# Feed-forward phase rescheduled: vector-engine quantisation order, scalar-engine row loop, and tensor-engine order of transposes, down and gate/up matmuls

A Trainium2 kernel in raw Bass, reviewed for correctness before it was run.

## The reference

~~~python
import numpy as np
import jax
import jax.numpy as jnp
def _softmax(x, axis=-1):
    return jax.nn.softmax(x, axis=axis)
def _gelu(x):
    return jax.nn.gelu(x, approximate=True)
def _silu(x):
    return jax.nn.silu(x)
def _sigmoid(x):
    return jax.nn.sigmoid(x)
def _layernorm(x, axis=-1, eps=1e-05):
    m = jnp.mean(x, axis=axis, keepdims=True)
    v = jnp.var(x, axis=axis, keepdims=True)
    return (x - m) / jnp.sqrt(v + eps)
def _scatter_add(tgt, idx, src, axis=0):
    return tgt.at[idx].add(src)
def _segment_sum(src, seg, n):
    return jax.ops.segment_sum(src, seg, n)
kernel_name = 'mk_seq_preln_d1_jaxref_r8_5138e8'
def setup_inputs(seed: int=0):
    np.random.seed(seed)
    _w = jnp.asarray
    def _L0_attn_setup():
        import jax, jax.numpy as jnp
        import numpy as np
        D_MODEL = 128
        NUM_HEADS = 16
        D_H = D_MODEL // NUM_HEADS
        BATCH, SEQ = (4, 256)
        key = jax.random.key(seed)
        kx, kq, kk, kv, ko = jax.random.split(key, 5)
        sigma = (2.0 / (D_MODEL + D_MODEL)) ** 0.5
        def trunc(k):
            return jax.random.truncated_normal(k, -3.0, 3.0, (D_MODEL, D_MODEL), dtype=jnp.float32) * sigma
        return {'x': jax.random.normal(kx, (BATCH, SEQ, D_MODEL), dtype=jnp.float32), 'Wq': trunc(kq), 'Wk': trunc(kk), 'Wv': trunc(kv), 'Wo': trunc(ko)}
    _L0_attn_in = _L0_attn_setup()
    def _L0_ffn_setup():
        import jax, jax.numpy as jnp
        import numpy as np
        BLOCK = 16
        _GRID = jnp.array([0.0, 0.5, 1.0, 1.5, 2.0, 3.0, 4.0, 6.0], dtype=jnp.float32)
        _MID = jnp.array([0.25, 0.75, 1.25, 1.75, 2.5, 3.5, 5.0], dtype=jnp.float32)
        def fp4_quant_dequant(x):
            shape = x.shape
            xb = x.reshape(shape[:-1] + (shape[-1] // BLOCK, BLOCK))
            scale = jnp.max(jnp.abs(xb), axis=-1, keepdims=True) / 6.0
            scale = jnp.maximum(scale, jnp.float32(1e-12))
            xn = xb / scale
            idx = jnp.searchsorted(_MID, jnp.abs(xn))
            q = _GRID[idx] * jnp.sign(xn) * scale
            return q.reshape(shape)
        def fp4_linear(x, w):
            xq = fp4_quant_dequant(x)
            wq = fp4_quant_dequant(w)
            return jnp.einsum('bsk,nk->bsn', xq, wq)
        key = jax.random.key(seed)
        k1, k2, k3, k4 = jax.random.split(key, 4)
        H, I = (128, 352)
        x = jax.random.normal(k1, (4, 512, H), dtype=jnp.float32)
        w_gate = jax.random.normal(k2, (I, H), dtype=jnp.float32) * 0.02
        w_up = jax.random.normal(k3, (I, H), dtype=jnp.float32) * 0.02
        w_down = jax.random.normal(k4, (H, I), dtype=jnp.float32) * 0.02
        return {'x': x, 'w_gate': w_gate, 'w_up': w_up, 'w_down': w_down}
    _L0_ffn_in = _L0_ffn_setup()
    _d = {'L0_attn_x': _L0_attn_in['x'], 'L0_attn_Wq': _L0_attn_in['Wq'], 'L0_attn_Wk': _L0_attn_in['Wk'], 'L0_attn_Wv': _L0_attn_in['Wv'], 'L0_attn_Wo': _L0_attn_in['Wo'], 'L0_ffn_w_gate': _L0_ffn_in['w_gate'], 'L0_ffn_w_up': _L0_ffn_in['w_up'], 'L0_ffn_w_down': _L0_ffn_in['w_down']}
    _x0 = _d['L0_attn_x']
    _d['L0_attn_x'] = jax.random.normal(jax.random.fold_in(jax.random.key(seed), 1), (8, 512, 128), dtype=_x0.dtype)
    del _x0
    return _d
def reference(L0_attn_x, L0_attn_Wq, L0_attn_Wk, L0_attn_Wv, L0_attn_Wo, L0_ffn_w_gate, L0_ffn_w_up, L0_ffn_w_down):
    def _L0_attn_ref(x, Wq, Wk, Wv, Wo):
        import jax, jax.numpy as jnp
        import numpy as np
        D_MODEL = 128
        NUM_HEADS = 16
        D_H = D_MODEL // NUM_HEADS
        BATCH, SEQ = (4, 256)
        B, S, D = x.shape
        H, Dh = (NUM_HEADS, D_H)
        q = jnp.einsum('oi,bsi->bso', Wq, x)
        k = jnp.einsum('oi,bsi->bso', Wk, x)
        v = jnp.einsum('oi,bsi->bso', Wv, x)
        q = q.reshape(B, S, H, Dh).transpose(0, 2, 1, 3)
        k = k.reshape(B, S, H, Dh).transpose(0, 2, 1, 3)
        v = v.reshape(B, S, H, Dh).transpose(0, 2, 1, 3)
        scale = 1.0 / jnp.sqrt(jnp.asarray(Dh, dtype=x.dtype))
        score = jnp.einsum('bhnd,bhmd->bhnm', q, k) * scale
        causal = jnp.tril(jnp.ones((S, S), dtype=bool))
        score = jnp.where(causal, score, -jnp.inf)
        attn = jax.nn.softmax(score, axis=-1)
        out = jnp.einsum('bhnm,bhmd->bhnd', attn, v)
        out = out.transpose(0, 2, 1, 3).reshape(B, S, D)
        return jnp.einsum('oi,bsi->bso', Wo, out)
    def _L0_ffn_ref(x, w_gate, w_up, w_down):
        import jax, jax.numpy as jnp
        import numpy as np
        BLOCK = 16
        _GRID = jnp.array([0.0, 0.5, 1.0, 1.5, 2.0, 3.0, 4.0, 6.0], dtype=jnp.float32)
        _MID = jnp.array([0.25, 0.75, 1.25, 1.75, 2.5, 3.5, 5.0], dtype=jnp.float32)
        def fp4_quant_dequant(x):
            shape = x.shape
            xb = x.reshape(shape[:-1] + (shape[-1] // BLOCK, BLOCK))
            scale = jnp.max(jnp.abs(xb), axis=-1, keepdims=True) / 6.0
            scale = jnp.maximum(scale, jnp.float32(1e-12))
            xn = xb / scale
            idx = jnp.searchsorted(_MID, jnp.abs(xn))
            q = _GRID[idx] * jnp.sign(xn) * scale
            return q.reshape(shape)
        def fp4_linear(x, w):
            xq = fp4_quant_dequant(x)
            wq = fp4_quant_dequant(w)
            return jnp.einsum('bsk,nk->bsn', xq, wq)
        gate = fp4_linear(x, w_gate)
        y = fp4_linear(x, w_up)
        h = jax.nn.silu(gate) * y
        return fp4_linear(h, w_down)
    x = L0_attn_x
    x = x + _L0_attn_ref(_layernorm(x, axis=-1), L0_attn_Wq, L0_attn_Wk, L0_attn_Wv, L0_attn_Wo)
    x = x + _L0_ffn_ref(_layernorm(x, axis=-1), L0_ffn_w_gate, L0_ffn_w_up, L0_ffn_w_down)
    return x
_drawn_inputs = setup_inputs
def setup_inputs(seed=0):
    import zlib
    import numpy as np
    out = dict(_drawn_inputs(seed))
    spreads = {}
    factors = {'L0_ffn_w_gate': 5.744, 'L0_ffn_w_up': 5.587, 'L0_ffn_w_down': 5.616}
    for name, (base, spread) in spreads.items():
        noise = np.random.default_rng([zlib.crc32(name.encode()), seed]).standard_normal(out[name].shape)
        drawn = base * np.exp(spread * noise) if base else spread * noise
        out[name] = jnp.asarray(drawn.astype(out[name].dtype))
    for name, factor in factors.items():
        out[name] = (out[name] * factor).astype(out[name].dtype)
    return out
~~~

## The kernel before

This version passed the check below.

Parts that the change does not touch are left out, as marked.

~~~python
from contextlib import ExitStack
import concourse.bass as bass
from concourse import mybir
ALU = mybir.AluOpType
ACT = mybir.ActivationFunctionType
AX = mybir.AxisListType.X
F32 = mybir.dt.float32
BF16 = mybir.dt.bfloat16
I32 = mybir.dt.int32
P = 128
B = 8
S = 512
D = 128
H = 16
DH = D // H
NT = S // P
G = 4
NG = H // G
SCALE = float(DH) ** -0.5
EPS = 1e-5
MASKED = -1e30
TWO_ONES = 0x3F803F80
PAIRS = ((0, 1), (0, 0), (0, 2), (1, 0), (1, 1), (2, 0))
NR = DH * len(PAIRS)
NZ = 96
NS_ROWS = NZ + 2
SU = 11
TU = 10
RING = 3
F = 352
BLK = 16
FT = 3
FR = F - (FT - 1) * P
MAGIC = 1.5 * 2.0 ** 22
NUDGE = 1.0 + 2.0 ** -22
TINY = 1e-12
def slot_order(g, first, last):
    ahead = not (last and g >= NG - 2)
    behind = not (first and g == 0)
    m = {0: ["V", "xT", "Qp", "Kp", None, "Qm"], 1: ["A3T", "A3W", None, None, "Km", None]}.get(g, [None] * 6)
# ... lines 41 to 55 left out
    for step, k in order:
        if step is None:
            continue
        if step in ("FS", "FN", "FQ", "FX"):
            out.append((step, k))
            continue
        if step in ("S", "split") and not ahead:
            continue
        if step == "sh" and last and g == NG - 1:
# ... lines 65 to 67 left out
        if step in ("A3T", "A3W") and first:
            continue
        if (step in ("LN1", "LNr") and g != 2) or (step == "LN2" and g != 3):
            continue
        if step in ("LN1", "LNr", "LN2", "xT", "Qp", "Kp", "Qm", "Km") and last:
# ... lines 73 to 77 left out
SHARED = ("sh", "V", "xT", "Qp", "Kp", "A3T", "A3W", "Wg", "Wu", "Wd")
def shared_list(first, last):
    return [(g, s) for g in range(NG) for s, _ in slot_order(g, first, last) if s in SHARED]
SHARED_BEFORE = 4
SHARED_FIRST = shared_list(True, False)
SHARED_MID = shared_list(False, False)
SHARED_LAST = shared_list(False, True)
def shared_no(b, g, step):
    if isinstance(b, int) and b == 0:
        return SHARED_BEFORE + SHARED_FIRST.index((g, step)) + 1
    start = SHARED_BEFORE + len(SHARED_FIRST)
    if isinstance(b, int) and b >= B:
        done = start + (B - 2) * len(SHARED_MID) + len(SHARED_LAST)
        return done + ["A3T", "A3W"].index(step) + 1
    steps = SHARED_LAST if isinstance(b, int) and b == B - 1 else SHARED_MID
    return (b - 1) * len(SHARED_MID) + (start + steps.index((g, step)) + 1)
def part_rows(side, part):
    c = [i for i, pair in enumerate(PAIRS) if pair[side] == part]
    step = c[1] - c[0] if len(c) > 1 else 1
    assert c == list(range(c[0], c[-1] + 1, step))
    return c[0], len(c), step
# ... lines 99 to 114 left out
T_UNITS = [[(0, a)] for a in range(G)] + [[(1, a), (3, a)] for a in range(G)] + \
          [[(2, a), (2, a + 1)] for a in (0, 2)]
PV_LAST = 2
MASK_NO = {0: 1, 1: 2, 3: 3, 2: 4}
def layer(nc, x, w_attn, w_gate, w_up, w_down, out, scratch):
    ctx = ExitStack()
    with ctx:
        def sb(name, shape, dt=F32):
            return ctx.enter_context(nc.sbuf_tensor(name, shape, dt))
        def pb(name, shape, dt=F32):
            return ctx.enter_context(nc.psum_tensor(name, shape, dt))
        def sem(name):
            return ctx.enter_context(nc.semaphore(name))
# ... lines 128 to 170 left out
        NH = NT * F
# ... lines 172 to 199 left out
        out_v = out.rearrange("b (t p) d -> p b t d", p=P)
        def rows(engine, body):
            body(0, True, False)
            with engine.Fori(1, B - 1) as b:
                body(b, False, False)
            body(B - 1, False, True)
        def wait_apart(engine, semaphore, value, passed):
            engine.wait_ge(semaphore, value)
            if not isinstance(value, int):
                engine.sem_inc(passed, 1)
        def bits(ap):
# ... lines 211 to 215 left out
        def quantise_step(eng, i, src, n, am, sc, iv, v, c, t, dst):
            k = n // BLK
            am, sc, iv = am[:, 0:k], sc[:, 0:k], iv[:, 0:k]
            if i == 0:
                return eng.tensor_reduce(am, blocks(src), AX, ALU.max, apply_absolute_value=True)
            if i == 1:
                return eng.tensor_scalar(sc, am, 1.0 / 6.0, TINY, ALU.mult, ALU.max)
# ... lines 223 to 245 left out
        HARGS = (hh[:, :], NH, amax, scl, inv, hv, hc, ht, hq[:, :])
        XARGS = (xn[:, :, :].rearrange("p t d -> p (t d)"), S, amaxx, sclx, invx, xv, xc, xt_, xq[:, :])
# ... lines 248 to 255 left out
        def x_norm(act, nb):
            act.wait_ge(f_rstd, nb + 1)
            if not (isinstance(nb, int) and nb == 0):
                wait_apart(act, x_quant, nb * 7 - 2, passed_act)
            for t in range(NT):
# ... lines 261 to 263 left out
        def x_step(dve, nb, i):
            if i == 0:
                dve.wait_ge(f_norm, nb + 1)
            else:
                dve.wait_ge(x_quant, nb * 7 + i)
            quantise_step(nc.vector, i, *XARGS).then_inc(x_quant, 1)
        def x_scaled(dve, nb):
            dve.wait_ge(x_rounding, nb * 2 + 2)
            if not (isinstance(nb, int) and nb == 0):
                dve.wait_ge(xqT_full, nb)
            quantise_step(nc.vector, 9, *XARGS).then_inc(xq_ready, 1)
# ... lines 275 to 288 left out
        ATTENTION_USES = shared_no(B, 0, "A3W")
        def turned_x(act, nb):
            act.wait_ge(xqT_full, nb + 1)
            if not (isinstance(nb, int) and nb == 0):
                act.wait_ge(gate_full, nb * NT)
            nc.scalar.activation(xqT[:, :], sh[:, :], ACT.Copy).then_inc(xqT_ready, 1)
        def turn_x(pe, nb):
            pe.wait_ge(xq_ready, nb + 1)
            pe.wait_ge(shared_drained, ATTENTION_USES - (2 if isinstance(nb, int) and nb == 0 else 0))
            if not (isinstance(nb, int) and nb == 0):
                wait_apart(pe, xqT_ready, nb, passed_pe)
            for t in range(NT):
                last = nc.tensor.transpose(sh[:, t * P:(t + 1) * P], xq[:, t * P:(t + 1) * P], ident[:, :])
            last.then_inc(xqT_full, 1)
        def gate_up(pe, b, tiles, first):
            pe.wait_ge(xqT_ready, b + 1)
            for t in tiles:
                if not (first and t < 2):
                    pe.wait_ge(h_done, b * NT + (t - 1))
                nc.tensor.matmul(gate_bank[t % 2][:, 0:F], xqT[:, t * P:(t + 1) * P], wgT[:, :], start=True, stop=True)
                nc.tensor.matmul(up_bank[t % 2][:, 0:F], xqT[:, t * P:(t + 1) * P], wuT[:, :], start=True, stop=True)\
                    .then_inc(gate_full, 1)
        FIRST_STACK = 16 * 2 * len(PAIRS)
        def parts_free(engine, nb, stored, n, passed):
            if isinstance(nb, int):
                if nb == 1:
                    engine.wait_ge(first_stack, FIRST_STACK)
            else:
                wait_apart(engine, stored, (nb - 1) * n, passed)
        def sync_attention(sp):
# ... lines 319 to 353 left out
            sp.dma_start(qk[NZ:NS_ROWS, 0, 0:G, :], shrow[:, :]).then_inc(shift_loaded[0], 16)
            def body(b, first, last):
                for g in range(NG):
                    if g == 0:
# ... lines 358 to 360 left out
                    elif not last:
                        wait_apart(sp, st_full, b * (NG * TU) + TU * g, passed_sync)
                        load_stack(b + 1, g - 1)
                    if (g != 1 or last) and not (last and g == NG - 1):
                        load_shift(b, g)
                    if g == 0 and not last:
                        for side in range(2):
                            for part in range(3):
                                if (side, part) == (1, 1):
                                    load_shift(b, 1)
                                store_part(b + 1, side, part)
            rows(sp, body)
        def pool_attention(pool):
            nc.gpsimd.memset(ident[:, :], 0.0).then_inc(consts, 1)
# ... lines 375 to 403 left out
            def keep_causal(g, j, b):
                if j == 2:
                    v = pt[:, g % 2, 8:10, :].rearrange("p k (e n) -> p (k e) n", e=2)[:, :, 0:P]
                else:
                    bank, col = t_place(j, 0)
                    v = pt[:, g % 2, bank:bank + G, col:col + P]
                nc.gpsimd.affine_select(out=v, in_=v, compare_op=ALU.is_ge, fill=0.0, base=0,
                                        pattern=[[0, G], [1, P]], channel_multiplier=-1).then_inc(mask_done, 1)
            def body(b, first, last):
                for g in range(NG):
                    for step, k in slot_order(g, first, last):
# ... lines 415 to 426 left out
                        elif step == "FQ" and k == 0:
                            round_x(pool, k)
            rows(pool, body)
        def scalar_attention(act):
            def hi(nb, side, no):
# ... lines 432 to 446 left out
            drain(shrow[:, :], shb[0:2 * G, 0:S], 4)
            def body(b, first, last):
                for g in range(NG):
                    for step, k in slot_order(g, first, last):
# ... lines 451 to 461 left out
                        elif step == "V":
                            if not first:
                                act.wait_ge(pv_done, b * NG)
                            else:
                                act.wait_ge(zeroed, 3)
                            drain(vaug[:, :, :, 0:DH], sh[:, :].rearrange("p (t h d) -> p t h d", t=NT, h=H),
# ... lines 468 to 486 left out
                        elif step == "Wd":
                            act.wait_ge(shared_full, shared_no(b, g, step))
                            nc.scalar.activation(wdT[:, 0:FT - 1, :].rearrange("p t d -> p (t d)"), sh[:, 0:(FT - 1) * P], ACT.Copy)
                            nc.scalar.activation(wdT[0:FR, FT - 1, :], sh[0:FR, (FT - 1) * P:FT * P], ACT.Copy)\
                                .then_inc(shared_drained, 1)
            rows(act, body)
            act.wait_ge(pv_done, B * NG)
            nc.scalar.activation(ots[:, :], ot[:, :], ACT.Copy).then_inc(ot_drained, 1)
            turned_x(act, 0)
            drain(onT[:, :], sh[:, :], shared_no(B, 0, "A3T"))
        def vector_attention(dve):
# ... lines 498 to 514 left out
            def remainder(nb, side):
                dve.wait_ge(hi_ready, 2 * nb + 1 + side)
                if not (isinstance(nb, int) and nb == 0):
                    dve.wait_ge(lo_ready, 2 * nb)
                nc.vector.tensor_tensor(rest[:, side, :], sh[:, :], parts[:, side, 0, :], ALU.subtract).then_inc(rest_ready, 1)
                dve.wait_ge(rest_ready, 2 * nb + 1 + side)
                dve.sem_inc(shared_drained, 1)
            def reduce_unit(slot, u, bank):
                i, a, k = s_unit(u)
                n0 = slot * SU
                if u == 0 and not (isinstance(slot, int) and slot == 0):
                    dve.wait_ge(shift_ready, slot)
                dve.wait_ge(sm_full, n0 + (u + 1))
                w = P * (i + 1)
                nc.vector.tensor_reduce(nmax[:, i, a:a + k], sm[bank][:, 0:k * w].rearrange("p (k n) -> p k n", k=k),
                                        AX, ALU.max, negate=True).then_inc(sm_reduced, 1)
            def split_shift(slot):
                dve.wait_ge(sm_reduced, slot * SU + SU)
# ... lines 533 to 548 left out
            def quantise_weights(i):
                NW = 2 * FT * P + F
                if i == 0:
                    dve.wait_ge(fw_loaded, 16 * (2 * FT + 1))
                else:
                    dve.wait_ge(w_quant, i)
                quantise_step(nc.vector, i, wraw[:, :], NW, amax, scl, inv, wtmp[:, 0, :], wtmp[:, 1, :], wtmp[:, 2, :],
# ... lines 556 to 571 left out
            for s0 in range(2):
# ... lines 573 to 576 left out
                split_shift(s0)
            def body(b, first, last):
                for g in range(NG):
                    for step, k in slot_order(g, first, last):
# ... lines 581 to 602 left out
                            x_stats(dve, k)
                        elif step == "FQ":
                            if k == 0:
                                for i in range(7):
                                    x_step(dve, k, i)
                        elif step == "FX":
                            x_scaled(dve, k)
                        elif step == "A3W":
                            add_x(b - 1, shared_no(b, g, "A3W"))
            rows(dve, body)
            normalise(NG - 1, B * NG - 1)
            for i in range(7):
                x_step(dve, 1, i)
            add_x(B - 1, shared_no(B, 0, "A3W"))
        def tensor_attention(pe):
            def claim(no):
                if not (isinstance(no, int) and no == 1):
                    pe.wait_ge(shared_drained, no - 1)
            def transpose_x(nb, no):
                pe.wait_ge(xn_ready, nb + 1)
                claim(no)
                for t in range(NT):
                    last = nc.tensor.transpose(sh[:, t * P:(t + 1) * P], xn[:, t, :], ident[:, :])
                last.then_inc(shared_full, 1)
            def project(side, no):
                claim(no)
                nc.tensor.matmul(sh[:, :], wa[:, side, :], xnT[:, :], start=True, stop=True).then_inc(shared_full, 1)
            def project_v(no):
                claim(no)
                for t in range(NT):
                    last = nc.tensor.matmul(sh[:, t * P:(t + 1) * P], xnT[:, t * P:(t + 1) * P], wa[:, 2, :],
                                            start=True, stop=True)
                last.then_inc(shared_full, 1)
            def max_unit(g, u, bank):
                i, a0, k = s_unit(u)
                w = P * (i + 1)
                for a in range(a0, a0 + k):
                    h = G * g + a
                    o = sm[bank][:, (a - a0) * w:(a - a0 + 1) * w]
                    nc.tensor.matmul(o, qk[0:NZ, 0, h, P * i:P * i + P], qk[0:NZ, 1, h, 0:w], start=True, stop=False)
                    last = nc.tensor.matmul(o[:, w - P:w], identb[:, :], maskb[:, :], start=False, stop=True)
                last.then_inc(sm_full, 1)
            def exp_unit(g, u, b, first):
                n = TU * g + u
                if n >= RING:
                    pe.wait_ge(exp_done, b * (NG * TU) + (n - RING + 1))
                elif n == 0 and not first:
                    pe.wait_ge(exp_done, b * (NG * TU))
                for j, a in T_UNITS[u]:
                    bank, col = t_place(j, a)
                    w = S - P * j
                    h = G * g + a
                    o = st[n % RING][:, col:col + w]
                    last = nc.tensor.matmul(o, qk[0:NS_ROWS, 1, h, P * j:P * j + P], qk[0:NS_ROWS, 0, h, P * j:S],
                                            start=True, stop=True)
                last.then_inc(st_full, 1)
            def weigh_v(g, j, b):
                pe.wait_ge(mask_done, b * (NG * NT) + (NT * g + MASK_NO[j]))
                for a in range(G):
                    bank, col = t_place(j, a)
                    w = S - P * j
                    last = nc.tensor.matmul(ot[32 * a:32 * a + 32, P * j:S], vaug[:, j, G * g + a, :],
                                            pt[:, g % 2, bank, col:col + w], start=(j == 0), stop=(j == PV_LAST),
                                            skip_group_check=True)
                if j == PV_LAST:
                    last.then_inc(pv_done, 1)
            def transpose_o(slot):
                pe.wait_ge(ot_drained, slot + 1)
                for t in range(NT):
                    last = nc.tensor.transpose(ot[:, t * P:(t + 1) * P], ots[:, t * P:(t + 1) * P], ident[:, :])
                last.then_inc(ot_turned, 1)
            def transpose_on(nb, no):
                pe.wait_ge(on_ready, nb * NG + NG)
                claim(no)
                for t in range(NT):
                    last = nc.tensor.transpose(sh[:, t * P:(t + 1) * P], on[:, t, :], ident[:, :])
                last.then_inc(shared_full, 1)
            def project_o(no):
                claim(no)
                for t in range(NT):
                    last = nc.tensor.matmul(sh[:, t * P:(t + 1) * P], onT[:, t * P:(t + 1) * P], wa[:, 3, :],
                                            start=True, stop=True)
                last.then_inc(shared_full, 1)
            def turn_weights(step, no):
                pe.wait_ge(w_quant, 10)
                claim(no)
                at = {"Wg": 0, "Wu": FT * P, "Wd": 2 * FT * P}[step]
                for t in range(FT):
                    n = min(P, F - t * P)
                    if step == "Wd":
                        last = nc.tensor.transpose(sh[0:n, t * P:t * P + P], wraw[:, at + t * P:at + t * P + n], ident[:, :])
                    else:
                        last = nc.tensor.transpose(sh[:, t * P:t * P + n], wraw[0:n, at + t * P:at + t * P + P],
                                                   ident[0:n, 0:n])
                last.then_inc(shared_full, 1)
            def transpose_shift(slot, no):
                pe.wait_ge(shift_ready, slot + 1)
                claim(no)
                for t in range(NT):
                    last = nc.tensor.transpose(shb[0:2 * G, t * P:(t + 1) * P],
                                               shift[:, t, :, :].rearrange("p r a -> p (r a)"), identb[:, :])
                last.then_inc(shared_full, 1)
            pe.wait_ge(consts, 7)
            pe.wait_ge(w_loaded, 16)
            transpose_x(0, 1)
            project(0, 2)
            project(1, 3)
            for s0 in range(2):
                pe.wait_ge(first_stack, FIRST_STACK)
                for u in range(SU):
                    n = s0 * SU + u
                    if n >= RING:
                        pe.wait_ge(sm_reduced, n - RING + 1)
                    max_unit(s0, u, n % RING)
                if s0 == 0:
                    transpose_shift(0, 4)
            def body(b, first, last):
                for g in range(NG):
                    for step, k in slot_order(g, first, last):
                        if step == "T":
                            if k == 0:
                                pe.wait_ge(shift_loaded[g], b * 16 + 16)
                            exp_unit(g, k, b, first)
                        elif step == "sh":
                            transpose_shift(b * NG + (g + 1), shared_no(b, g, "sh"))
                        elif step == "S":
                            ga = (g + 2) % NG
                            if k == 0 and not (first and g < 2):
                                pe.wait_ge(stack_loaded[ga], b * 16 + (0 if g < 2 else 16))
                            n = SU * g + k
                            if n < RING:
                                n = {0: RING - 1 if first else RING - 2, 1: RING - 1}.get(n)
                            if n is not None:
                                pe.wait_ge(sm_reduced, b * (NG * SU) + (2 * SU + n - RING + 1))
                            max_unit(ga, k, (SU * g + k) % RING)
                        elif step == "PV":
                            if k == 0 and not (first and g == 0):
                                pe.wait_ge(on_ready, b * NG + g)
                            if k == 0 and g == 0:
                                pe.wait_ge(shared_drained, shared_no(b, g, "V"))
                            weigh_v(g, k, b)
                        elif step == "V":
                            project_v(shared_no(b, g, "V"))
                        elif step == "turn":
                            transpose_o(b * NG + (g - 1))
                        elif step == "xT":
                            transpose_x(b + 1, shared_no(b, g, "xT"))
                        elif step == "Qp":
                            project(0, shared_no(b, g, "Qp"))
                        elif step == "Kp":
                            project(1, shared_no(b, g, "Kp"))
                        elif step == "A3T":
                            transpose_on(b - 1, shared_no(b, g, "A3T"))
                        elif step == "A3W":
                            project_o(shared_no(b, g, "A3W"))
                        elif step in ("Wg", "Wu", "Wd"):
                            turn_weights(step, shared_no(b, g, step))
            rows(pe, body)
            pe.wait_ge(exp_done, B * NG * TU)
            pe.wait_ge(sm_reduced, B * NG * SU)
            transpose_o(B * NG - 1)
            turn_x(pe, 0)
            pe.wait_ge(xqT_ready, 1)
            transpose_on(B - 1, shared_no(B, 0, "A3T"))
            gate_up(pe, 0, (0, 1), True)
            project_o(shared_no(B, 0, "A3W"))
            gate_up(pe, 0, (2, 3), True)
        def vector_ffn(dve):
            def h_step(b, i):
                if i:
                    dve.wait_ge(h_quant, b * 7 + i)
                quantise_step(nc.vector, i, *HARGS).then_inc(h_quant, 1)
            def h_scaled(b):
                dve.wait_ge(h_rounding, b * 2 + 2)
                if not (isinstance(b, int) and b == 0):
                    dve.wait_ge(hqT_full, b * NT)
                quantise_step(nc.vector, 9, *HARGS).then_inc(hq_ready, 1)
            def multiply(b, t):
                dve.wait_ge(silu_done, b * NT + (t + 1))
                nc.vector.tensor_tensor(hh[:, F * t:F * t + F], sg[:, t % 2, :], up_bank[t % 2][:, 0:F],
                                        ALU.mult).then_inc(h_done, 1)
            def body(b, first, last):
                def x(*steps):
                    if not (first or last):
                        for i in steps:
                            x_step(dve, b + 1, i)
                def h(*steps):
                    for i in steps:
                        h_step(b, i)
                multiply(b, 0)
                multiply(b, 1)
                x(0, 1, 2, 3)
                multiply(b, 2)
                x(4)
                multiply(b, 3)
                x(5, 6)
                if not last:
                    x_stats(dve, b + 2)
                dve.wait_ge(h_done, b * NT + NT)
                h(0)
                if first:
                    x_scaled(dve, 1)
                else:
                    h_scaled(b - 1)
                    dve.wait_ge(hq_ready, b)
                h(1, 2, 3)
                if not (first or last):
                    x_scaled(dve, b + 1)
                h(4, 5, 6)
            rows(dve, body)
            h_scaled(B - 1)
        def pool_ffn(pool):
            def round_h(b):
                pool.wait_ge(h_quant, b * 7 + 7)
                quantise_step(nc.gpsimd, 7, *HARGS).then_inc(h_rounding, 1)
                pool.wait_ge(h_rounding, b * 2 + 1)
                quantise_step(nc.gpsimd, 8, *HARGS).then_inc(h_rounding, 1)
            def body(b, first, last):
                if not last:
                    round_x(pool, b + 1)
                    x_rstd(pool, b + 2)
                round_h(b)
            rows(pool, body)
        def scalar_ffn(act):
            def turned_h(b, tiles):
                for t in tiles:
                    act.wait_ge(hqT_full, b * NT + (t + 1))
                    nc.scalar.activation(hqT[:, t % 2, 0:(FT - 1) * P], h_bank[t % 2][:, 0:(FT - 1) * P], ACT.Copy)
                    nc.scalar.activation(hqT[0:FR, t % 2, (FT - 1) * P:], h_bank[t % 2][0:FR, (FT - 1) * P:FT * P], ACT.Copy)\
                        .then_inc(hqT_ready, 1)
            def silu(b, tiles, first):
                for t in tiles:
                    act.wait_ge(gate_full, b * NT + (t + 1))
                    if not (first and t < 2):
                        act.wait_ge(h_done, b * NT + (t - 1))
                    nc.scalar.activation(sg[:, t % 2, :], gate_bank[t % 2][:, 0:F], ACT.Silu).then_inc(silu_done, 1)
            def finish(b):
                act.wait_ge(down_full, b + 1)
                nc.scalar.activation(xs[:, bass.ds(NT * b, NT), :], ot[:, :].rearrange("p (t d) -> p t d", t=NT),
                                     ACT.Copy).then_inc(y_done, 1)
            def body(b, first, last):
                silu(b, (0, 1), first)
                if not (isinstance(b, int) and b < 2):
                    finish(b - 2)
                silu(b, (2, 3), first)
                if not first:
                    turned_h(b - 1, range(3))
                if not last:
                    turned_x(act, b + 1)
                    x_norm(act, b + 2)
                if not first:
                    turned_h(b - 1, (3,))
            body(0, True, False)
            body(1, False, False)
            with act.Fori(2, B - 1) as b:
                body(b, False, False)
            body(B - 1, False, True)
            finish(B - 2)
            turned_h(B - 1, range(NT))
            finish(B - 1)
        def tensor_ffn(pe):
            def down_row(b, first, ahead):
                if not first:
                    pe.wait_ge(y_done, b)
                nc.tensor.matmul(ot[:, :], ident[:, :], xs[:, bass.ds(NT * b, NT), :].rearrange("p t d -> p (t d)"),
                                 start=True, stop=False, skip_group_check=True)
                pe.wait_ge(hq_ready, b + 1)
                def turn_h(t):
                    if not (first and t < 2):
                        pe.wait_ge(hqT_ready, b * NT + (t - 1))
                    for f in range(FT):
                        n = min(P, F - f * P)
                        last = nc.tensor.transpose(h_bank[t % 2][0:n, f * P:(f + 1) * P], hq[:, F * t + f * P:F * t + f * P + n],
                                                   ident[:, :])
                    last.then_inc(hqT_full, 1)
                def down(t):
                    pe.wait_ge(hqT_ready, b * NT + (t + 1))
                    for f in range(FT):
                        n = min(P, F - f * P)
                        last = nc.tensor.matmul(ot[:, t * P:(t + 1) * P], hqT[0:n, t % 2, f * P:(f + 1) * P], wdT[0:n, f, :],
                                                start=False, stop=(t == NT - 1 and f == FT - 1), skip_group_check=True)
                    if t == NT - 1:
                        last.then_inc(down_full, 1)
                turn_h(0)
                for t in range(NT):
                    if t + 1 < NT:
                        if t == 2 and ahead:
                            turn_x(pe, b + 2)
                        turn_h(t + 1)
                    if t >= 2 and ahead:
                        gate_up(pe, b + 2, (t - 2,), False)
                    down(t)
            turn_x(pe, 1)
            gate_up(pe, 1, (0, 1), False)
            gate_up(pe, 1, (2, 3), False)
            down_row(0, True, True)
            with pe.Fori(2, B - 1) as b:
                gate_up(pe, b, (2, 3), False)
                down_row(b - 1, False, True)
            gate_up(pe, B - 1, (2, 3), False)
            down_row(B - 2, False, False)
            down_row(B - 1, False, False)
        def sync_ffn(sp):
            def store(b):
                wait_apart(sp, y_done, b + 1, passed_sync)
                sp.dma_start(out_v[:, b, :, :], xs[:, bass.ds(NT * b, NT), :]).then_inc(stored, 16)
            store(0)
            with sp.Fori(1, B) as b:
                store(b)
            sp.wait_ge(stored, 16 * B)
        @block.sync
        def _(sp):
            sync_attention(sp)
            sync_ffn(sp)
        @block.gpsimd
        def _(pool):
            pool_attention(pool)
            pool_ffn(pool)
        @block.scalar
        def _(act):
            scalar_attention(act)
            scalar_ffn(act)
        @block.vector
        def _(dve):
            vector_attention(dve)
            vector_ffn(dve)
        @block.tensor
        def _(pe):
            tensor_attention(pe)
            tensor_ffn(pe)
def kernel(**inputs):
    import numpy as _np
    import concourse.bacc as _bacc
    from concourse import mybir as _mybir
    from concourse.bass_utils import run_bass_kernel_spmd as _run
    def turned(name, by_width):
        w = _np.asarray(inputs[name]).T
        return w.reshape(D, H, DH).transpose(0, 2, 1).reshape(D, D) if by_width else w
    w_attn = _np.stack([turned("L0_attn_Wq", True), turned("L0_attn_Wk", True),
                        turned("L0_attn_Wv", False), turned("L0_attn_Wo", False)], axis=1)
    arrays = {"x": inputs["L0_attn_x"], "w_attn": w_attn, "w_gate": inputs["L0_ffn_w_gate"],
              "w_up": inputs["L0_ffn_w_up"], "w_down": inputs["L0_ffn_w_down"]}
    arrays = {k: _np.ascontiguousarray(a) for k, a in arrays.items()}
    nc = _bacc.Bacc("TRN2", target_bir_lowering=False, num_devices=1)
    aps = {k: nc.dram_tensor(k, a.shape, _mybir.dt.from_np(a.dtype), kind="ExternalInput").ap() for k, a in arrays.items()}
    out = nc.dram_tensor("out", (B, S, D), _mybir.dt.float32, kind="ExternalOutput").ap()
    scratch = nc.dram_tensor("stack_rows", (B, 2, len(PAIRS), D, S), _mybir.dt.bfloat16, kind="Internal").ap()
    layer(nc, aps["x"], aps["w_attn"], aps["w_gate"], aps["w_up"], aps["w_down"], out, scratch)
    r = _run(nc, [arrays], core_ids=[0])
    return r.results[0]["out"]
~~~

## The change

The change tightens the software pipeline of the feed-forward rows. The vector engine scales the next row's quantised input right after the previous row's hidden tensor, so the tensor engine can transpose it earlier. The tensor engine transposes two hidden tiles up front, turns the next row's input, and places gate/up matmuls between the down matmuls. The scalar engine starts the next row's first two SiLU tiles inside the current row and finishes the previous row at the end of each trip, so one `rows` loop replaces the peeled one.

~~~diff
--- before.py
+++ after.py
@@ -799,17 +799,14 @@
                 if not last:
                     x_stats(dve, b + 2)
                 dve.wait_ge(h_done, b * NT + NT)
                 h(0)
-                if first:
-                    x_scaled(dve, 1)
-                else:
+                if not first:
                     h_scaled(b - 1)
+                if not last:
+                    x_scaled(dve, b + 1)
                     dve.wait_ge(hq_ready, b)
-                h(1, 2, 3)
-                if not (first or last):
-                    x_scaled(dve, b + 1)
-                h(4, 5, 6)
+                h(1, 2, 3, 4, 5, 6)
             rows(dve, body)
             h_scaled(B - 1)
         def pool_ffn(pool):
             def round_h(b):
@@ -840,25 +837,24 @@
                 act.wait_ge(down_full, b + 1)
                 nc.scalar.activation(xs[:, bass.ds(NT * b, NT), :], ot[:, :].rearrange("p (t d) -> p t d", t=NT),
                                      ACT.Copy).then_inc(y_done, 1)
             def body(b, first, last):
-                silu(b, (0, 1), first)
-                if not (isinstance(b, int) and b < 2):
-                    finish(b - 2)
                 silu(b, (2, 3), first)
                 if not first:
-                    turned_h(b - 1, range(3))
+                    turned_h(b - 1, (0, 1))
                 if not last:
                     turned_x(act, b + 1)
                     x_norm(act, b + 2)
+                    silu(b + 1, (0,), False)
+                if not first:
+                    turned_h(b - 1, (2,))
+                if not last:
+                    silu(b + 1, (1,), False)
                 if not first:
                     turned_h(b - 1, (3,))
-            body(0, True, False)
-            body(1, False, False)
-            with act.Fori(2, B - 1) as b:
-                body(b, False, False)
-            body(B - 1, False, True)
-            finish(B - 2)
+                    finish(b - 1)
+            silu(0, (0, 1), True)
+            rows(act, body)
             turned_h(B - 1, range(NT))
             finish(B - 1)
         def tensor_ffn(pe):
             def down_row(b, first, ahead):
@@ -883,16 +879,17 @@
                                                 start=False, stop=(t == NT - 1 and f == FT - 1), skip_group_check=True)
                     if t == NT - 1:
                         last.then_inc(down_full, 1)
                 turn_h(0)
+                turn_h(1)
+                if ahead:
+                    turn_x(pe, b + 2)
                 for t in range(NT):
-                    if t + 1 < NT:
-                        if t == 2 and ahead:
-                            turn_x(pe, b + 2)
-                        turn_h(t + 1)
-                    if t >= 2 and ahead:
-                        gate_up(pe, b + 2, (t - 2,), False)
                     down(t)
+                    if t < 2:
+                        if ahead:
+                            gate_up(pe, b + 2, (t,), False)
+                        turn_h(t + 2)
             turn_x(pe, 1)
             gate_up(pe, 1, (0, 1), False)
             gate_up(pe, 1, (2, 3), False)
             down_row(0, True, True)
~~~

## The check

The check is the build for the chip, then a run in the instruction-level simulator with its race detector on. The run must end, and the outputs must be finite and agree with the reference within bounds. The ways it can end:

A. it passes
B. a data race: two accesses to the same memory (SBUF, PSUM or DRAM) that nothing orders, a PSUM bank conflict among them
C. a semaphore race: a wait that different increments can meet, or an increment or clear that is not ordered with a wait and can change what the wait sees
D. deadlock or hang: instructions wait on each other for ever, whether the build finds the cycle, the simulator stops, or the run times out
E. NaN or inf turns up in an output or on the way
F. wrong values: finite, but they differ from the reference by more than the check allows
G. a read of memory that was never written or still holds another tile's data, or an access out of bounds
H. the build refuses the kernel: no space, an operand or instruction that the hardware rules do not allow, or a check of the builder such as low-precision accumulation
I. the chip stops the program with an error

## The review, before the run

**Scalar against tensor order.** SiLU tiles still run in order: (0,0), (0,1), then (b,2), (b,3), (b+1,0), (b+1,1). `silu_done` and `gate_full` therefore keep their numbering. In trip 1, ACT drains `turned_h(0,(0,1))` and then runs `turned_x(2)`, which needs `xqT_full` ≥ 3. PE reaches `turn_x(2)` right after `turn_h(1)`. `silu(2,(0,))` needs `gate_full` ≥ 9, which follows `down(0)` (`hqT_ready` ≥ 1). `turned_h(0,(2,))`, `silu(2,(1,))`, `turned_h(0,(3,))` and `finish(0)` match PE's remaining order. No cycle found.

**Ends of the loops.** The last `ahead` row is `down_row(5)`, which supplies `gate_up(7,(0,1))` for ACT's trip 6. `down_row(6)` needs `y_done` ≥ 6, given by `finish(5)` in trip 6. `down_row(7)` needs 7, given by `finish(6)` in trip 7. `x_norm(8)` was already issued before the change.

**`h_bank` and `hqT`.** `turn_h(t)` waits `hqT_ready` ≥ 4b+t-1, so tile t-2 has been drained. `hqT[t%2]` is rewritten only after `turn_h(t)`, which PE issues after `down(t-2)`: `turn_h(2)` follows `down(0)` and `turn_h(3)` follows `down(1)`. Safe.

**`sh`, `xq`, `xqT`.** `turn_x(nb)` waits `xqT_ready` ≥ nb. `turned_x(nb)` waits `gate_full` ≥ 4nb. `x_scaled(nb)` waits `xqT_full` ≥ nb. Safe.

**`gate_bank`, `up_bank`, `sg`.** They are still guarded by `h_done` ≥ 4b+t-1. Safe.

**`ot`, `xs`.** `finish(b-1)` waits `down_full` ≥ b, and the next row's start matmul waits `y_done` ≥ b. Safe.

**Pool.** `h_scaled(b-1)` waits `h_rounding` ≥ 2b before the steps that overwrite `hv`, `hc`, `ht`. Safe.

**First vector trip.** `dve.wait_ge(hq_ready, 0)` is vacuous and harmless.

**Vector scale buffer: the least trusted place.** `HARGS` carries one `scl`. Step 1 writes it (`eng.tensor_scalar(sc, am, 1.0 / 6.0, TINY, ...)`). Step 9, in `h_scaled`, must multiply the rounded values by that scale; its body is not shown, but its name and the arguments say so.

The order in a trip is `h(0)` of row b, `h_scaled(b-1)`, then `h(1...)` of row b. So `h_scaled(b-1)` reads row b-1's `scl`, and the next hidden step overwrites it.

`dve.wait_ge(hq_ready, b)` orders the two. It used to sit in the `else` of `if first`, so it ran on trips 1 to 7. It now sits under `if not last`, so it runs on trips 0 to 6 and is missing on trip 7, where `h_scaled(6)` does run.

On trip 7 the sequence is:
- `h(0)` brings `h_quant` to 50.
- `h_scaled(6)` streams 1408 elements per partition, reads the 88 scales and increments only `hq_ready`.
- `h_step(7, 1)` waits `h_quant` ≥ 50, which `h(0)` met before `h_scaled(6)` was issued, then writes all 88 scales.

`x_scaled` is skipped on that trip, so nothing stands between them. The first wait that implies `h_scaled(6)` has finished is the one before step 2, which is too late.

Both accesses are on one engine, so the question is whether program order counts. The Trainium skill's VectorE page says the drain between vector operations is no data-visibility fence, though its measurements are of read-after-write. The kernel treats write-after-read on this engine as needing a wait: `reduce_unit` waits `shift_ready` before rewriting `nmax`, which `split_shift` appears to read. The old unconditional `hq_ready` wait had no visible job but `scl`. Values would probably still be right under in-order execution; the detector is what should object.

**Numerics.** Arithmetic and accumulation order are unchanged.

Chances: A 20%, B 68%, C 3%, D 3%, E 1%, F 2%, G 1%, H 2%, I 0%.

Forecast: B.

## The result

The version failed with a data race.

~~~text
RaceCondition: Single-core race (core 0)
WRITE(scl) without proper synchronization with prior op READ(scl) which is DVE instruction #849, but this WRITE is only synchronized with DVE instructions through #848.
Prior Instruction I-2234 : DVE TensorTensor wait:S[hqT_full]>=24 out=[dt.float32@hq_set:[[1408, 128], [1, 1408]]] in=[dt.float32@pt_set:[[10240, 128], [1, 1408]], dt.float32@scl_set:[[88, 128], [1, 88], [0, 16]]] op=AluOpType.mult  update:S[hq_ready]++1
Current Instruction I-2236 : DVE TensorScalarPtr wait:S[h_quant]>=50 out=[dt.float32@scl_set:[[88, 128], [1, 88]]] in=[dt.float32@amax_set:[[88, 128], [1, 88]], 0.16666666666666666, 0.000000000001] op0=AluOpType.mult reverse0=False op1=AluOpType.max reverse1=False apply_transpose=False is_tensor_scalar_addr=False is_scalar_tensor_tensor=False is_tensor_tensor_scan=False negate_second_output=False  update:S[h_quant]++1
~~~

## The repair

A later version passed the same check. Against the failing version:

~~~diff
--- before.py
+++ after.py
@@ -798,18 +798,19 @@
                 x(5, 6)
                 if not last:
                     x_stats(dve, b + 2)
                 dve.wait_ge(h_done, b * NT + NT)
                 h(0)
                 if not first:
                     h_scaled(b - 1)
                 if not last:
                     x_scaled(dve, b + 1)
+                if not first:
                     dve.wait_ge(hq_ready, b)
                 h(1, 2, 3, 4, 5, 6)
             rows(dve, body)
             h_scaled(B - 1)
         def pool_ffn(pool):
             def round_h(b):
                 pool.wait_ge(h_quant, b * 7 + 7)
                 quantise_step(nc.gpsimd, 7, *HARGS).then_inc(h_rounding, 1)
                 pool.wait_ge(h_rounding, b * 2 + 1)
~~~

## Why

The fault is the guard around one wait in `vector_ffn`. The changed body reads `if not first: h_scaled(b - 1)`, then `if not last:` with both `x_scaled(dve, b + 1)` and `dve.wait_ge(hq_ready, b)` under it.

The wait belongs to `h_scaled`, which runs on trips 1 to 7. The guard now belongs to `x_scaled`, which runs on trips 0 to 6. Before the change the wait sat in the `else` of `if first`, so it ran on trips 1 to 7. After it, trip 0 has a wait for 0 that does nothing, and trip 7 has no wait.

The buffer at stake is `scl`. `HARGS` passes one `scl` for every row. Step 1 writes it, and step 9, the multiply in `h_scaled`, reads it. A trip issues `h(0)` of row b, then `h_scaled(b - 1)`, then step 1 of row b. So the scales of row b-1 are read just before row b overwrites them.

The tool message matches trip 7 by its wait values:
- The prior instruction waits `hqT_full` ≥ 24. That is `dve.wait_ge(hqT_full, b * NT)` for row 6, so it is `h_scaled(6)`. It reads the 88 scales, each repeated 16 times, and updates only `hq_ready`.
- The current instruction waits `h_quant` ≥ 50. That is `b * 7 + i` with b = 7 and i = 1. Rows 0 to 6 give 49 increments and `h(0)` of row 7 gives the fiftieth.

The fiftieth increment comes from an instruction issued before `h_scaled(6)`. Meeting that wait therefore says nothing about the multiply. This is what the tool means by "only synchronized with DVE instructions through #848" while the read is #849.

Trips 1 to 6 keep the wait. `x_scaled` stands before it there, but it uses `sclx` and plays no part in the conflict over `scl`.

The repair adds `if not first:` in front of `dve.wait_ge(hq_ready, b)` and leaves `x_scaled` under `if not last`. Trip 7 now waits for `hq_ready` ≥ 7. `hq_ready` rises once per `h_scaled`, and `h_scaled(0)` to `h_scaled(6)` make seven, so the wait can pass only when the last of these has finished reading. That is a real ordering edge from the read to the write, not a way around the checker. Dropping the empty wait from trip 0 has no effect.

The repair shown is that one line. The new order in `scalar_ffn` and `down_row`, and the merged `h(1, 2, 3, 4, 5, 6)`, stay as they were, and the later version passed. They have nothing to do with the failure.

The evidence does not settle whether the failing version would have produced wrong numbers, because the run stopped at the race.

## On a chip

Nothing shown settles this: both accesses are on the Vector engine, whose queue is strict FIFO, so the short write would have to overtake a read issued before it. The Trainium skill's VectorE page warns that the drain between operations is no data-visibility fence, but it measures stale reads after writes, not a write overtaking an earlier read. Harm on a chip is therefore neither shown nor ruled out; only the checker is seen to object.

## The review in hindsight

The review was right in letter, buffer, trip and pair of instructions. The step that decided it was to list the trips on which the wait runs beside the trips on which `h_scaled` runs: "it runs on trips 0 to 6 and is missing on trip 7, where `h_scaled(6)` does run". It then checked whether another wait covered the gap and found that `h_quant` ≥ 50 was met by `h(0)`, issued before the multiply. The tool message gives the same 50, the same 88 scales and the same 1408 elements.

Step 9's body was left out above. The review inferred from the names that it reads `scl`, and the message confirms it.

There is one small flaw. It writes "The old unconditional `hq_ready` wait", although it had said earlier that the wait sat in the `else` of `if first`. The argument does not depend on that word. The review also rightly left open whether the values would have been wrong.

## What to carry to other kernels

When a change moves waits between `if first` and `if last` branches, write down for each wait the trips on which it runs, and beside it the trips on which the access it protects runs; the peeled first and last trips are where the two sets can come apart. For a buffer that one engine reads and then rewrites, check that the awaited increment implies that the reader has finished, as the reader's own does, or that of a later compute instruction on the same engine. A count already met by an instruction issued before the reader on the same engine does not order the reader for the race detector.
